# A change to a kernel

A Trainium2 kernel in raw Bass. Each change is traced through the code before it is run; then its result is given, and at the end why.

## The inputs

From the reference program:

~~~python
kernel_name = 'mk_early_fusion_d1_tok_img768_r4_8f9491'
~~~

The reference program's inputs, by name, type and shape:

~~~text
x: float32 [32, 3, 224, 224]
txt: float32 [32, 128, 192]
L0_tok_ln_gamma: float32 [3840]
L0_tok_ln_beta: float32 [3840]
L0_tok_W: float32 [3840, 192]
L0_tok_b: float32 [192]
L0_attn_W_attn: float32 [192, 576]
L0_attn_b_attn: float32 [576]
L0_attn_W_proj: float32 [192, 192]
L0_attn_b_proj: float32 [192]
L0_ffn_switch_w: float32 [192, 8]
L0_ffn_switch_b: float32 [8]
L0_ffn_w1: float32 [8, 192, 768]
L0_ffn_b1: float32 [8, 768]
L0_ffn_w2: float32 [8, 768, 192]
L0_ffn_b2: float32 [8, 192]
~~~

## The kernel

This version passes the check below. Parts that the changes do not touch are left out, as marked.

~~~python
from contextlib import ExitStack
import concourse.bass as bass
from concourse import mybir
F32 = mybir.dt.float32
F32R = mybir.dt.float32r
BF16 = mybir.dt.bfloat16
F16 = mybir.dt.float16
I32 = mybir.dt.int32
ALU = mybir.AluOpType
ACT = mybir.ActivationFunctionType
AX_X = mybir.AxisListType.X
D = 192
HC = D // 2
HEADS, HD = 12, 16
HG = HEADS // 2
EXPERTS, FF = 8, 768
FCH = FF // 128
PIX, PCH = 121, 8
NPATCH, NTXT = 196, 128
T = NPATCH + NTXT
HT = T // 3
ROWS = [HT, HT, HT]
OFF = [0, HT, 2 * HT]
PATCHES = [HT, NPATCH - HT]
LEAD = HT - PATCHES[1]
PADDED = 2 * HT
WIN = 64
QB = 54
PLACE = 200
NBLK = T // QB
KW = QB + WIN - 1
PAD = WIN - 1
VTOK = 2 * QB
VD = HEADS * (HD + 1)
ORDER = [0, 3, 1, 4, 2, 5]
RG = HG // 2
PAIRS = NBLK // 2
GROUPS = 2 * RG
UNITS = PAIRS * RG
# ... lines 40 to 42 left out
VDX = VD + EXPERTS
DX = D + EXPERTS
# ... lines 45 to 49 left out
C_ID = 0
# ... lines 51 to 53 left out
C_EOFF = C_TOK + 3
# ... lines 55 to 61 stand in the diff
M_IX = M_MT + 3 * QB
MASKS = M_IX + KW
def cut(ap):
    return ap.bitcast(F32R)
# ... lines 66 to 68 left out
def build(nc, x, txt, wtok, gam, bet, btok, wattn, battn, wproj, bproj, wsw, bsw, w1, b1, w2, b2, const, numbers, out):
    NB = x.shape[0]
# ... lines 71 to 77 left out
    CW = C_KI + NTP
    with ExitStack() as ctx:
        def sb(name, shape, dt=F32):
            return ctx.enter_context(nc.sbuf_tensor(name, shape, dt))
        def sem(name):
            return ctx.enter_context(nc.semaphore(name))
        cst = sb("cst", [128, CW])
        ident = cst[:, C_ID:C_ID + 128]
        ones = sb("ones", [128, 128])
        onesb = sb("onesb", [128, 128], BF16)
# ... lines 88 to 106 left out
        rec = sb("rec", [128, HEADS])
# ... lines 108 to 118 left out
        OHb = sb("OHb", [128, 3, EXPERTS], BF16)
        POS = sb("POS", [128, 3, EXPERTS])
        SLF = sb("SLF", [128, 3])
        SLI = sb("SLI", [128, 3], I32)
        BASE = sb("BASE", [128, EXPERTS])
# ... lines 124 to 157 left out
        def front(name, shape):
            return front_turn.enter_context(nc.sbuf_tensor(name, shape, F32))
# ... lines 160 to 163 left out
        XTH = front("XTH", [HC + 1, 2, T])
        XTL = front("XTL", [HC, 2, T])
        WAH = front("WAH", [HC + 1, 2, 2 * D])
        WAL = front("WAL", [HC + 1, 2, 2 * D])
# ... lines 168 to 172 left out
        def batch(name, shape, dt=F32):
            return batch_turn.enter_context(nc.sbuf_tensor(name, shape, dt))
# ... lines 175 to 182 left out
        utrib = batch("utrib", [128, 128], BF16)
        mqb = batch("mqb", [2 * QB, 4, KW], BF16)
        MM = batch("MM", [KW + 1, NBLK, 2 * HG, QB], BF16)
# ... lines 186 to 199 left out
        ssq = batch("ssq", [PIX, PADDED])
        H = batch("H", [128, 3, D])
# ... lines 202 to 217 stand in the diff
        PME = batch("PME", [128, EXPERTS, TILES])
# ... lines 219 to 226 left out
        QD = arena[0:HC, 0:4 * T].rearrange("p (s g t) -> p s g t", s=2, g=2)
# ... lines 228 to 245 left out
        ST = banks("ST", [128, RG, 512])
        G = banks("G", [128, 4, 512])
        Y = banks("Y", [128, 512])
# ... lines 249 to 258 left out
        s_exp = sem("s_exp")
# ... lines 260 to 269 stand in the diff
        p_set = sem("p_set")
        p_tok = sem("p_tok")
        p_xt = sem("p_xt")
        p_qkv = sem("p_qkv")
        p_st = sem("p_st")
# ... lines 275 to 277 left out
        p_smax = sem("p_smax")
        p_sw = sem("p_sw")
        p_mt = sem("p_mt")
# ... lines 281 to 286 left out
        a_sq = sem("a_sq")
# ... lines 288 to 293 stand in the diff
        a_yt = sem("a_yt")
# ... lines 295 to 303 left out
        d_xt = sem("d_xt")
# ... lines 305 to 309 left out
        d_norm = sem("d_norm")
        d_h2 = sem("d_h2")
# ... lines 312 to 314 left out
        d_max = sem("d_max")
# ... lines 316 to 322 stand in the diff
        d_tab = sem("d_tab")
# ... lines 324 to 332 left out
        c_back = sem("c_back")
        c_sq = sem("c_sq")
        c_route = sem("c_route")
        c_srch = sem("c_srch")
        c_moe = sem("c_moe")
        g_set = sem("g_set")
        g_we = sem("g_we")
        g_te = sem("g_te")
        g_il = sem("g_il")
# ... lines 342 to 355 left out
                 for c in range(2) for e in range(0, EXPERTS, 2)]
# ... lines 357 to 363 stand in the diff
        @block.sync
        def _(sp):
            def load_txt(i):
                words = txt[bass.ds(i, 1), :, :].rearrange("o t d -> t (o d)")
                sp.dma_start(H[PATCHES[1]:HT, 1, :], words[0:LEAD, :]).then_inc(s_txt, 16)
                sp.dma_start(H[0:HT, 2, :], words[LEAD:NTXT, :]).then_inc(s_txt, 16)
            def load_img(i):
                sp.dma_start(img[:, :, :], x[bass.ds(i, 1), :, :, :].rearrange("o p k n -> p (o k) n")).then_inc(
                    s_img, 16)
# ... lines 373 to 386 left out
            sp.dma_start(WVV[HC:HC + 1, 1, :, 0:HD],
                         battn[2 * D:3 * D].rearrange("(o h d) -> o h d", o=1, d=HD)).then_inc(s_set, 16)
            sp.dma_start(WP[0:HC, :, 0:D], wproj.rearrange("(c k) n -> k c n", c=2)).then_inc(s_set, 16)
            sp.dma_start(WP[HC:HC + 1, 1, 0:D], bproj.rearrange("(o d) -> o d", o=1)).then_inc(s_set, 16)
            sp.dma_start(SBB[:, :], bsw.partition_broadcast(128)).then_inc(s_set, 16)
# ... lines 392 to 412 stand in the diff
                for par, rows, before in ((0, QB, PAD), (1, VTOK, KW - VTOK)):
# ... lines 414 to 431 stand in the diff
            sp.wait_ge(s_pd, 16)
# ... lines 433 to 460 left out
        @block.gpsimd
# ... lines 462 to 468 stand in the diff
            gp.wait_ge(s_cst, 16 * 5)
            for s, place in ((3, WTM2), (4, WTM3)):
                gp.wait_ge(s_ws[s], 16)
                nc.gpsimd.tensor_tensor(place[:, :, :], WS[:, s, :, :], GM[:, s, :].unsqueeze(2).broadcast_to(
                    [PIX, PCH, D]), ALU.mult).then_inc(g_we, 1)
# ... lines 474 to 482 stand in the diff
                    [KW + 1, 2 * HG, QB])).then_inc(g_set, 1)
            gp.wait_ge(g_set, SETS)
# ... lines 485 to 497 left out
            def second(a):
                gp.wait_ge(d_mv2, a + 1)
                nc.gpsimd.tensor_tensor(ve2[:, :], ROW[:, :, DX + 1], epsc[:, :], ALU.add).then_inc(g_e2, 1)
                gp.wait_ge(g_e2, a + 1)
                nc.gpsimd.tensor_tensor(ROW[:, :, DX + 1], ve2[:, :], neghalf[:, :], ALU.pow).then_inc(g_r2, 1)
            def scatter(a):
                gp.wait_ge(d_row, a + 1)
                hold()
                for j in range(3):
                    gp.indirect_dma_start(XS[:, :], bass.IndirectOffsetOnAxis(ap=SLI[0:ROWS[j], j:j + 1], axis=0),
                                          ROW[0:ROWS[j], j, :], None, bounds_check=DUMMY - 1,
                                          oob_is_err=False).then_inc(s_scat, 16)
            def image_low(i):
                gp.wait_ge(a_ih, i + 1)
                if not (isinstance(i, int) and i == 0):
# ... lines 513 to 535 stand in the diff
            def factors(k, u):
                pm, base = RT[:, u, DX + 2:DX + 3], k * KEEP
                gp.wait_ge(d_cmp, k + 1)
                nc.gpsimd.tensor_tensor(at[:, u, :], at[:, u, :], among[:, u, :], ALU.mult).then_inc(g_keep, 1)
# ... lines 540 to 569 left out
        def _(act):
            copy = nc.scalar.copy
            def square(i):
                act.wait_ge(s_img, 16 * (i + 1))
                if not (isinstance(i, int) and i == 0):
                    act.wait_ge(d_sq, i)
                nc.scalar.activation(sq[:, :, :], img[:, :, :], ACT.Square).then_inc(a_sq, 1)
# ... lines 577 to 582 stand in the diff
                if j == 2:
                    act.wait_ge(p_pv, 3 * a + 1)
                elif j == 0 and not (isinstance(a, int) and a == 0):
                    act.wait_ge(p_pv, 3 * a)
                nc.scalar.activation(PR[:, j % 2, :, :, :, :, :].rearrange("p m o g s q -> p m (o g s q)"),
                                     ST[0:KW, :, 0:8 * QB], ACT.Exp).then_inc(a_exp, 1)
            def y_turned(a, j):
# ... lines 590 to 629 stand in the diff
                    act.wait_ge(d_h2, 3 * i)
                act.wait_ge(d_xn, i + 1)
                copy(R[:, :, 0:D], H[:, :, :]).then_inc(a_r, 1)
# ... lines 633 to 669 stand in the diff
            act.wait_ge(d_sw, 1)
            for high, weights in ((WAH, WA), (WVH, WV)):
                for c in range(2):
                    copy(cut(high[0:HC + c, c, :]), weights[0:HC + c, c, :]).then_inc(a_wh, 1)
            act.wait_ge(d_we, 1)
# ... lines 675 to 688 stand in the diff
            act.wait_ge(s_scat, 48 * NB)
# ... lines 690 to 724 left out
        def _(pe):
            mm = nc.tensor.matmul
            def halves(o, lhs, rhs):
                mm(o, lhs(0, HC), rhs(0, HC), start=True, stop=False)
                return mm(o, lhs(1, HC + 1), rhs(1, HC + 1), start=False, stop=True)
            def tokens(i, j, chunks):
# ... lines 731 to 787 stand in the diff
                    mm(ST[0:2 * QB, r, 0:4 * KW], identb[0:2 * QB, 0:2 * QB],
                       mqb[:, 2 * min(u, 1):2 * min(u, 1) + 2, :].unsqueeze(2).broadcast_to([2 * QB, 2, 2, KW]),
                       start=True, stop=True, skip_group_check=True)
                for m in range(4):
                    t, g = 2 * u + m // 2, m % 2
                    for r in range(RG):
                        last = mm(ST[0:2 * QB, r, KW * m:KW * m + KW],
                                  QDb[32 * r:32 * r + 32, g, t, :, :].rearrange("p s q -> p (s q)"),
                                  KTb[32 * r:32 * r + 32, g, QB * t:QB * t + KW],
# ... lines 797 to 818 stand in the diff
                            last = mm(ST[0:KW, r, place:place + 2 * QB], KT[32 * r:32 * r + 32, g, QB * t:QB * t + KW],
                                      QD[32 * r:32 * r + 32, :, g, QB * t:QB * t + QB],
                                      start=False, stop=True, skip_group_check=True)
                last.then_inc(p_st, 1)
            def weighted(a, j):
# ... lines 824 to 920 stand in the diff
            for c in range(2):
# ... lines 922 to 945 left out
            for c in range(2):
                for half in range(2):
                    last = mm(ST[0:HC + c, 1, EXPERTS * c:EXPERTS * (c + 1)], WPT[:, half, c, 0:HC + c],
# ... lines 949 to 960 stand in the diff
            steps = TAU_STEPS + IDX_STEPS
# ... lines 962 to 1031 left out
        def _(dve):
            class Chain:
                def __init__(self, s, base=0):
                    self.s, self.base, self.n = s, base, 0
                def __call__(self, ins):
                    self.n += 1
                    ins.then_inc(self.s, 1)
                    dve.wait_ge(self.s, self.base + self.n)
# ... lines 1040 to 1046 stand in the diff
            v.memset(BASE[:, :], 0.0)
# ... lines 1048 to 1107 left out
            last.then_inc(d_sw, 1)
# ... lines 1109 to 1115 stand in the diff
                v.scalar_tensor_tensor(tvar[:, :, :], patches[:, :, D + 2:D + 3], 1.0 / PATCH_DIM, msq[:, :, :],
                                       ALU.mult, ALU.subtract).then_inc(d_tvar, 1)
# ... lines 1118 to 1138 left out
            def normed(i):
                dve.wait_ge(d_mv, i + 1)
                dve.wait_ge(g_r1, i + 1)
                if not (isinstance(i, int) and i == 0):
                    dve.wait_ge(p_xt, 2 * i)
                for j in range(3):
                    last = v.tensor_scalar(XN[:, j, :], H[:, j, :], MV[:, j, 0:1], rstd1[:, j:j + 1],
                                           ALU.subtract, ALU.mult)
                last.then_inc(d_xn, 1)
            def squares(i):
# ... lines 1149 to 1153 left out
                s(v.tensor_tensor(sq[:, 0:2, :], sq[:, 0:2, :], sq[:, 2:4, :], ALU.add))
# ... lines 1155 to 1182 stand in the diff
                    if not first:
                        dve.wait_ge(s_scat, 48 * a)
# ... lines 1185 to 1191 stand in the diff
                for j in range(3):
# ... lines 1193 to 1226 left out
            def place(a, link):
                dve.wait_ge(a_el, a + 1)
                link(v.tensor_reduce(ES[:, :], EL[:, :, :], AX_X, ALU.add))
# ... lines 1230 to 1238 stand in the diff
                link(v.tensor_reduce(SLF[:, :], POS[:, :, :], AX_X, ALU.add))
# ... lines 1240 to 1243 left out
                v.tensor_scalar(TK[:, :], TK[:, :], float(T), None, ALU.add).then_inc(d_row, 1)
# ... lines 1245 to 1299 stand in the diff
            body(NB + 1, False, False, True, False)
# ... lines 1301 to 1434 left out
def _constants(np, nb, times):
# ... lines 1436 to 1455 left out
    c[:, C_EOFF:C_EOFF + EXPERTS] = e * (nb * T + 128)
# ... lines 1457 to 1462 stand in the diff
# ... lines 1463 to 1465 left out
def kernel(**inputs):
# ... lines 1467 to 1477 left out
    patches = padded[:, cc, yy, xx].reshape(nb, PIX, PCH, NPATCH)
# ... lines 1479 to 1496 left out
~~~

## The check

Each version is built for the chip and then run in the instruction-level simulator with its race detector on. The run must end, and the outputs must be finite and agree with the reference within bounds. A version can fail by a data race, a semaphore race, a deadlock, NaN or inf, wrong values, a read of memory that it has not written, or a refusal by the build. The simulator fills memory that was never written with NaN and refuses most reads of bytes that still belong to an earlier tile.

## Change 1, to the kernel above

~~~diff
--- before.py
+++ after.py
@@ -55,7 +55,8 @@
 C_W8 = C_EOFF + EXPERTS
 C_EI = C_W8 + EXPERTS
 C_CNT = C_EI + EXPERTS
-C_KI = C_CNT + 1
+C_QM = C_CNT + 1
+C_KI = C_QM + 2
 M_UT = 0
 M_MQ = M_UT + 128
 M_MT = M_MQ + 3 * KW
@@ -202,16 +203,14 @@
         R = batch("R", [128, 3, DX])
         TMP = batch("TMP", [HT, 2, D])
         XN = batch("XN", [128, 3, D])
-        QS = batch("QS", [HC, 2, T])
-        QSb = batch("QSb", [HC, 2, T], BF16)
         KT = batch("KT", [HC, 2, PAD + T])
         KTb = batch("KTb", [HC, 2, PAD + T], BF16)
         QDb = batch("QDb", [HC, 2, NBLK, 2, QB], BF16)
         VT = batch("VT", [VTOK, 3, VDX])
         V = batch("V", [KW, NBLK, VD])
-        MX80 = batch("MX80", [2 * QB, 80])
-        M = MX80[:, 0:NBLK * GROUPS].rearrange("p (u t m g) -> p u t m g", u=PAIRS, t=2, m=RG)
-        mT = batch("mT", [NBLK * GROUPS, 2 * QB], BF16)
+        MX80 = batch("MX80", [2 * QB, PAIRS, 80])
+        M = MX80[:, :, 0:2 * GROUPS].rearrange("p u (t m g) -> p u t m g", t=2, m=RG)
+        mT = batch("mT", [2 * GROUPS, PAIRS, 2 * QB], BF16)
         ysb = batch("ysb", [128, 2, D])
         YT = batch("YT", [HC + 1, 2, T])
         ROW = batch("ROW", [128, 3, RW])
@@ -260,10 +259,8 @@
         s_w2 = sem("s_w2")
         s_img = sem("s_img")
         s_txt = sem("s_txt")
-        s_qd = sem("s_qd")
-        s_qdb = sem("s_qdb")
         s_v = sem("s_v")
-        s_mrow = sem("s_mrow")
+        s_mrow = [sem(f"s_mrow{u}") for u in range(PAIRS)]
         s_pd = sem("s_pd")
         s_px = sem("s_px")
         s_scat = sem("s_scat")
@@ -288,6 +285,7 @@
         a_wh = sem("a_wh")
         a_ih = sem("a_ih")
         a_xt = sem("a_xt")
+        a_qb = sem("a_qb")
         a_qk = sem("a_qk")
         a_v = sem("a_v")
         a_exp = sem("a_exp")
@@ -316,7 +314,7 @@
         d_ls = sem("d_ls")
         d_log = sem("d_log")
         d_oh = sem("d_oh")
-        d_mt = sem("d_mt")
+        d_mt = [sem(f"d_mt{u}") for u in range(PAIRS)]
         d_pref = sem("d_pref")
         d_row = sem("d_row")
         d_cn = sem("d_cn")
@@ -357,7 +355,7 @@
         parts += [(W2HL[:, e, :, 0, :], W2HL[:, e, :, 1, :], W2[:, e, :, 1, :]) for e in range(EXPERTS)]
         block = ctx.enter_context(nc.Block())
         SET_LOADS = 9
-        SETS = 8 + NBLK
+        SETS = 6 + NBLK
         SHIFTS = [3, 4, 0, 1, 2]
         EXP_LOADS = 5
         KEEP = 4
@@ -392,21 +390,14 @@
             sp.dma_start(B2[:, :, :], b2.partition_broadcast(128)).then_inc(s_set, 16)
             sp.wait_ge(d_set, 1)
             load_txt(0)
-            def front(i, more):
-                if more:
-                    sp.wait_ge(a_sq, i + 1)
-                    sp.wait_ge(a_ih, i + 1)
-                    sp.wait_ge(g_il, i + 1)
-                    load_img(i + 1)
-                sp.wait_ge(a_qk, 4 * i + 2)
-                for a in range(HG):
-                    sp.dma_start(QDb[HD * a:HD * a + HD, :, :, a % 2, :],
-                                 QSb[HD * a:HD * a + HD, :, :].rearrange("p g (t q) -> p g t q", q=QB)).then_inc(
-                                     s_qdb, 16)
-                if not (isinstance(i, int) and i == 0):
-                    sp.wait_ge(p_st, 3 * i)
-                for a in range(HG):
-                    sp.dma_start(QD[HD * a:HD * a + HD, a % 2, :, :], QS[HD * a:HD * a + HD, :, :]).then_inc(s_qd, 16)
+            def next_img(i):
+                sp.wait_ge(a_sq, i)
+                sp.wait_ge(a_ih, i)
+                sp.wait_ge(g_il, i)
+                load_img(i)
+            def body(i, more, more2):
+                if more2:
+                    next_img(i + 2)
                 if not (isinstance(i, int) and i == 0):
                     sp.wait_ge(p_pv, 3 * i)
                 sp.wait_ge(a_v, 2 * i + 2)
@@ -414,18 +405,22 @@
                     win = V[:, :, :].rearrange("p (s w) d -> p w s d", w=2)
                     sp.dma_start(win[before:KW, par, :, :], VT[0:rows, :, 0:VD]).then_inc(s_v, 16)
                     sp.dma_start(win[0:before, par, 1:3, :], VT[VTOK - before:VTOK, 0:2, 0:VD]).then_inc(s_v, 16)
-                sp.wait_ge(d_mt, i + 1)
-                sp.dma_start(MM[KW:KW + 1, :, :, :].rearrange("o t h q -> o (t h q)").rearrange(
-                    "o (m q) -> o m q", q=2 * QB), mT[:, :]).then_inc(s_mrow, 16)
+                def max_row(u):
+                    sp.wait_ge(d_mt[u], i + 1)
+                    sp.dma_start(MM[KW:KW + 1, 2 * u:2 * u + 2, :, :].rearrange("o t h q -> o (t h q)").rearrange(
+                        "o (m q) -> o m q", q=2 * QB), mT[:, u, :]).then_inc(s_mrow[u], 16)
+                max_row(0)
+                max_row(1)
                 if more:
                     sp.wait_ge(a_r, i + 1)
                     load_txt(i + 1)
-            front(0, NB > 1)
-            if NB > 2:
-                with sp.Fori(1, NB - 1) as i:
-                    front(i, True)
-            if NB > 1:
-                front(NB - 1, False)
+                max_row(2)
+            next_img(1)
+            body(0, True, True)
+            with sp.Fori(1, NB - 2) as i:
+                body(i, True, True)
+            body(NB - 2, True, False)
+            body(NB - 1, False, False)
             sp.wait_ge(d_row, NB)
             sp.dma_start(PD.rearrange("e p g -> p e g"), PME[:, :, :]).then_inc(s_pd, 16)
             sp.dma_start(TX, numbers).then_inc(s_px, 16)
@@ -462,7 +457,6 @@
         def _(gp):
             nc.gpsimd.memset(neghalf[:, :], -0.5).then_inc(g_set, 1)
             nc.gpsimd.memset(epsc[:, :], EPS).then_inc(g_set, 1)
-            nc.gpsimd.memset(QDb[:, :, :, :, :], 0.0).then_inc(g_set, 1)
             nc.gpsimd.memset(KT[:, :, :], 0.0).then_inc(g_set, 1)
             nc.gpsimd.memset(KTb[:, :, :], 0.0).then_inc(g_set, 1)
             nc.gpsimd.memset(V[:, :, :], 1.0).then_inc(g_set, 1)
@@ -474,9 +468,8 @@
             gp.wait_ge(g_we, 2)
             nc.gpsimd.tensor_tensor(WTM2[:, :, :], WTM2[:, :, :], WTM3[:, :, :], ALU.add).then_inc(g_we, 1)
             gp.wait_ge(g_we, 3)
-            nc.gpsimd.memset(QD[:, :, :, :], 0.0).then_inc(g_set, 1)
             nc.gpsimd.memset(YT[HC:HC + 1, :, :], 1.0).then_inc(g_set, 1)
-            gp.wait_ge(g_set, 8)
+            gp.wait_ge(g_set, 6)
             for t in range(NBLK):
                 at_mask = M_MT + QB * min(t, 2)
                 nc.gpsimd.tensor_copy(MM[:, t, :, :], masks[0:KW + 1, at_mask:at_mask + QB].unsqueeze(1).broadcast_to(
@@ -513,23 +506,26 @@
                     gp.wait_ge(p_tok, i)
                 nc.gpsimd.tensor_tensor(cut(imgL[:, :, 0:NPATCH]), img[:, :, :], imgH[:, :, 0:NPATCH],
                                         ALU.subtract).then_inc(g_il, 1)
+            def body(i, back, do_route, more, more2):
+                if do_route:
+                    scatter(i - 2)
+                if back:
+                    second(i - 1)
+                if more:
+                    front(i + 1)
+                if more2:
+                    image_low(i + 2)
             image_low(0)
             front(0)
             image_low(1)
-            front(1)
-            image_low(2)
-            second(0)
-            with gp.Fori(2, NB - 1) as i:
-                front(i)
-                image_low(i + 1)
-                scatter(i - 2)
-                second(i - 1)
-            front(NB - 1)
-            scatter(NB - 3)
-            second(NB - 2)
-            scatter(NB - 2)
-            second(NB - 1)
-            scatter(NB - 1)
+            body(0, False, False, True, True)
+            body(1, True, False, True, True)
+            with gp.Fori(2, NB - 2) as i:
+                body(i, True, True, True, True)
+            body(NB - 2, True, True, True, False)
+            body(NB - 1, True, True, False, False)
+            body(NB, True, True, False, False)
+            body(NB + 1, False, True, False, False)
             for n, (high, low, weights) in enumerate(parts):
                 gp.wait_ge(a_split, n + 1)
                 nc.gpsimd.tensor_tensor(cut(low), weights, high, ALU.subtract).then_inc(g_split, 1)
@@ -577,6 +573,7 @@
             def image_high(i):
                 if not (isinstance(i, int) and i == 0):
                     act.wait_ge(p_tok, i)
+                act.wait_ge(s_img, 16 * (i + 1))
                 copy(cut(imgH[:, :, 0:NPATCH]), img[:, :, :]).then_inc(a_ih, 1)
             def exps(a, j):
                 act.wait_ge(p_st, 3 * a + j + 1)
@@ -590,40 +587,46 @@
                 act.wait_ge(p_yt, 3 * a + j + 1)
                 if j == 0 and not (isinstance(a, int) and a == 0):
                     act.wait_ge(p_proj, 3 * a)
+                place = G[0:HC, 0, :] if j == 0 else ST[0:HC, j - 1, :]
                 for c in range(2):
-                    last = copy(YT[0:HC, c, :].rearrange("p (s j q) -> p s j q", s=2, j=3)[:, :, j, :],
-                                G[0:HC, 0, 128 * c:128 * c + 128].rearrange("p (s q) -> p s q", s=2)[:, :, 0:QB])
+                    last = copy(YT[0:HC, c, 2 * QB * j:2 * QB * j + 2 * QB].rearrange("p (s q) -> p s q", s=2),
+                                place[:, 128 * c:128 * c + 128].rearrange("p (s q) -> p s q", s=2)[:, :, 0:QB])
                 last.then_inc(a_yt, 1)
             def x_turned(i):
                 if not (isinstance(i, int) and i == 0):
                     act.wait_ge(p_qkv, 6 * i)
                 for c in range(2):
                     act.wait_ge(p_xt, 2 * i + c + 1)
-                    copy(cut(XTH[0:HC, c, :]), G[0:HC, 1 + c, 0:T]).then_inc(a_xt, 1)
+                    copy(cut(XTH[0:HC, c, :]), G[0:HC, 2 + c, 0:T]).then_inc(a_xt, 1)
             def queries_keys(i):
                 first = isinstance(i, int) and i == 0
                 if not first:
-                    act.wait_ge(s_qd, 16 * HG * i)
-                    act.wait_ge(s_qdb, 16 * HG * i)
-                for g in range(2):
-                    act.wait_ge(p_qkv, 6 * i + g + 1)
-                    bank = 3 * g
-                    act.mul(QS[:, g, :], G[0:HC, bank, 0:T], HD ** -0.5)
-                    act.mul(QSb[:, g, :], G[0:HC, bank, 0:T], HD ** -0.5).then_inc(a_qk, 1)
+                    act.wait_ge(p_smax, UNITS * i)
                 for g in range(2):
                     act.wait_ge(p_qkv, 6 * i + g + 3)
-                    if g == 0 and not first:
-                        act.wait_ge(p_st, 3 * i)
-                        act.wait_ge(p_smax, UNITS * i)
-                    copy(KT[0:HC, g, PAD:PAD + T], G[0:HC, 1 + g, 0:T])
-                    copy(KTb[:, g, PAD:PAD + T], G[0:HC, 1 + g, 0:T]).then_inc(a_qk, 1)
+                    for w in range(2):
+                        nc.scalar.activation(QDb[:, g, :, w, :], G[0:HC, 2 + g, 0:T].rearrange("p (t q) -> p t q", q=QB),
+                                       ACT.Identity, scale=cst[0:HC, C_QM + w:C_QM + w + 1])
+                for g in range(2):
+                    act.wait_ge(p_qkv, 6 * i + g + 5)
+                    last = copy(KTb[:, g, PAD:PAD + T], G[0:HC, g, 0:T])
+                last.then_inc(a_qb, 1)
+                if not first:
+                    act.wait_ge(p_st, 3 * i)
+                for g in (1, 0):
+                    copy(KT[0:HC, g, PAD:PAD + T], G[0:HC, g, 0:T]).then_inc(a_qk, 1)
+                for g in range(2):
+                    for w in range(2):
+                        last = nc.scalar.activation(QD[:, w, g, :], G[0:HC, 2 + g, 0:T], ACT.Identity,
+                                              scale=cst[0:HC, C_QM + w:C_QM + w + 1])
+                    last.then_inc(a_qk, 1)
             def values(i, n):
                 m0, m1 = ((0, 2), (2, 3))[n]
                 if n == 0 and not (isinstance(i, int) and i == 0):
                     act.wait_ge(s_v, 64 * i)
                     act.wait_ge(d_rx, i)
-                act.wait_ge(p_qkv, 6 * i + n + 5)
-                copy(VT[:, m0:m1, :], G[0:VTOK, (3, 1)[n], 0:(m1 - m0) * VDX].rearrange("p (m d) -> p m d", d=VDX)).then_inc(
+                act.wait_ge(p_qkv, 6 * i + n + 1)
+                copy(VT[:, m0:m1, :], G[0:VTOK, n, 0:(m1 - m0) * VDX].rearrange("p (m d) -> p m d", d=VDX)).then_inc(
                     a_v, 1)
             def residual(i, back):
                 if back:
@@ -633,37 +636,30 @@
             def router_exp(a):
                 act.wait_ge(d_ls, a + 1)
                 nc.scalar.activation(EL[:, :, :], LS[:, :, :], ACT.Exp).then_inc(a_el, 1)
-            def body(i, front, back, route, more):
+            def body(i, front, back, route, more, more2):
                 b, c = i - 1, i - 2
-                if back:
-                    exps(b, 0)
-                if more and back:
-                    square(i + 1)
-                if back:
-                    exps(b, 1)
-                if more and back:
-                    image_high(i + 1)
-                if back:
-                    exps(b, 2)
-                    y_turned(b, 0)
                 if front:
                     x_turned(i)
-                    queries_keys(i)
-                if more and not back:
+                if more:
                     square(i + 1)
-                    image_high(i + 1)
+                if front:
+                    values(i, 0)
+                    values(i, 1)
                 if back:
                     y_turned(b, 1)
+                    y_turned(b, 2)
                 if route:
                     router_exp(c)
                 if front:
-                    values(i, 0)
-                if back:
-                    y_turned(b, 2)
+                    queries_keys(i)
+                    residual(i, back)
+                    exps(i, 0)
+                if more2:
+                    image_high(i + 2)
                 if front:
-                    values(i, 1)
-                    residual(i, back)
-            act.wait_ge(s_img, 16)
+                    exps(i, 1)
+                    exps(i, 2)
+                    y_turned(i, 0)
             image_high(0)
             act.wait_ge(d_set, 1)
             act.wait_ge(s_set, 16 * SET_LOADS)
@@ -675,14 +671,15 @@
             copy(cut(WEH[:, :, :]), WE[:, :, :]).then_inc(a_wh, 1)
             act.wait_ge(g_set, SETS)
             square(0)
-            body(0, True, False, False, True)
-            body(1, True, True, False, True)
-            body(2, True, True, True, True)
-            with act.Fori(3, NB - 1) as i:
-                body(i, True, True, True, True)
-            body(NB - 1, True, True, True, False)
-            body(NB, False, True, True, False)
-            body(NB + 1, False, False, True, False)
+            image_high(1)
+            body(0, True, False, False, True, True)
+            body(1, True, True, False, True, True)
+            with act.Fori(2, NB - 2) as i:
+                body(i, True, True, True, True, True)
+            body(NB - 2, True, True, True, True, False)
+            body(NB - 1, True, True, True, False, False)
+            body(NB, False, True, True, False, False)
+            body(NB + 1, False, False, True, False, False)
             act.wait_ge(s_exp, 16 * EXP_LOADS)
             act.wait_ge(s_set, 16 * SET_LOADS)
             act.wait_ge(d_row, NB)
@@ -731,57 +728,61 @@
                 if j == 0 and chunks[0] == 0:
                     pe.wait_ge(g_il, i + 1)
                     if not (isinstance(i, int) and i == 0):
-                        pe.wait_ge(a_v, 2 * i - 1)
+                        pe.wait_ge(a_qk, 4 * i - 3)
                 for k in chunks:
                     for a, w in ((imgH, WEH), (imgH, WEL), (imgL, WEH)):
-                        mm(G[0:HT, 3, PLACE * j:PLACE * j + D + 2], cut(a[:, k, HT * j:HT * j + HT]), cut(w[:, k, :]),
+                        mm(G[0:HT, 1, PLACE * j:PLACE * j + D + 2], cut(a[:, k, HT * j:HT * j + HT]), cut(w[:, k, :]),
                            start=(k == 0 and a is imgH and w is WEH), stop=(k == PCH - 1 and a is imgL))
             def patch_squares(i):
                 pe.wait_ge(d_sq, i + 1)
                 for j in range(2):
-                    last = mm(G[0:HT, 3, PLACE * j + D + 2:PLACE * j + D + 3], ssq[:, HT * j:HT * j + HT],
+                    last = mm(G[0:HT, 1, PLACE * j + D + 2:PLACE * j + D + 3], ssq[:, HT * j:HT * j + HT],
                               cst[0:PIX, C_CNT:C_CNT + 1], start=True, stop=True)
                 last.then_inc(p_tok, 1)
             def x_turn(i, back):
                 pe.wait_ge(d_tok, i + 1)
                 pe.wait_ge(d_xn, i + 1)
                 if not (isinstance(i, int) and i == 0):
-                    pe.wait_ge(a_v, 2 * i)
+                    pe.wait_ge(a_qk, 4 * i)
+                    if not (isinstance(i, int) and i == 1):
+                        pe.wait_ge(d_h2, 3 * (i - 1))
                 for c in range(2):
                     for j in range(3):
-                        last = nc.tensor.transpose(G[0:HC, 1 + c, OFF[j]:OFF[j] + ROWS[j]],
+                        last = nc.tensor.transpose(G[0:HC, 2 + c, OFF[j]:OFF[j] + ROWS[j]],
                                                    XN[0:ROWS[j], j, c * HC:(c + 1) * HC],
                                                    ident[0:ROWS[j], 0:ROWS[j]])
                     last.then_inc(p_xt, 1)
             SPLIT = [(XTH, 0, c, HC + c) for c in range(2)] + [(XTH, 1, c, HC + c) for c in range(2)] + [
                 (XTL, 0, c, HC) for c in range(2)]
-            def project_qk(i, back):
-                pe.wait_ge(a_xt, 2 * i + 2)
-                for n in range(4):
-                    bank = (0, 3, 1, 2)[n]
-                    if n == 0 and back:
+            def project_qk(i, n):
+                bank = (2, 3, 0, 1)[n]
+                if n == 0:
+                    pe.wait_ge(d_xt, 2 * i + 2)
+                if n >= 2:
+                    pe.wait_ge(a_v, 2 * i + n - 1)
+                for m, (xs, part, c, r) in enumerate(SPLIT):
+                    last = mm(G[0:HC, bank, 0:T], cut((WAH, WAL)[part][0:r, c, HC * n:HC * n + HC]),
+                              cut(xs[0:r, c, :]), start=(m == 0), stop=(m == len(SPLIT) - 1))
+                last.then_inc(p_qkv, 1)
+            def project_v(i, m, back):
+                if m == 0:
+                    pe.wait_ge(a_xt, 2 * i + 2)
+                    if back:
                         pe.wait_ge(a_yt, 3 * (i - 1) + 1)
-                    for m, (xs, part, c, r) in enumerate(SPLIT):
-                        if n == 0 and xs is XTL:
-                            pe.wait_ge(d_xt, 2 * i + c + 1)
-                        last = mm(G[0:HC, bank, 0:T], cut((WAH, WAL)[part][0:r, c, HC * n:HC * n + HC]),
-                                  cut(xs[0:r, c, :]), start=(m == 0), stop=(m == len(SPLIT) - 1))
-                    last.then_inc(p_qkv, 1)
-            def project_v(i, m):
-                n = m // 2
-                pe.wait_ge(a_qk, 4 * i + 2 + n)
                 for k, (xs, part, c, r) in enumerate(SPLIT):
-                    last = mm(G[0:VTOK, (3, 1)[n], VDX * (m % 2):VDX * (m % 2) + VDX],
+                    if m == 0 and xs is XTL:
+                        pe.wait_ge(d_xt, 2 * i + c + 1)
+                    last = mm(G[0:VTOK, m // 2, VDX * (m % 2):VDX * (m % 2) + VDX],
                               cut(xs[0:r, c, VTOK * m:VTOK * (m + 1)]), cut((WVH, WVL)[part][0:r, c, :]),
                               start=(k == 0), stop=(k == len(SPLIT) - 1))
                 if m > 0:
                     last.then_inc(p_qkv, 1)
             def maxima(i, u, back):
                 if u == 0:
-                    pe.wait_ge(s_qdb, 16 * HG * (i + 1))
-                    pe.wait_ge(a_qk, 4 * i + 4)
+                    pe.wait_ge(a_qb, i + 1)
                     if back:
                         pe.wait_ge(a_exp, 3 * i)
+                        pe.wait_ge(a_yt, 3 * i)
                 for r in range(RG):
                     if u > 0:
                         pe.wait_ge(d_max, UNITS * i + RG * (u - 1) + r + 1)
@@ -797,22 +798,28 @@
                                   start=False, stop=True, skip_group_check=True)
                         if m == 3:
                             last.then_inc(p_smax, 1)
-            def max_turn(i):
-                pe.wait_ge(d_max, UNITS * i + UNITS)
-                nc.tensor.transpose(ST[0:80, 1, 0:2 * QB], MX80[:, :], ident[0:2 * QB, 0:2 * QB]).then_inc(p_mt, 1)
+            def max_turn(i, u, route):
+                pe.wait_ge(d_max, UNITS * i + RG * (u + 1))
+                if u > 0:
+                    pe.wait_ge(d_mt[u - 1], i + 1)
+                elif route:
+                    pe.wait_ge(d_pref, i - 1)
+                elif not (isinstance(i, int) and i == 0):
+                    pe.wait_ge(d_norm, 3 * i)
+                nc.tensor.transpose(Y[0:80, 0:2 * QB], MX80[:, u, :], ident[0:2 * QB, 0:2 * QB]).then_inc(p_mt, 1)
             def scores(a, j):
                 if j == 0:
-                    pe.wait_ge(s_qd, 16 * HG * (a + 1))
-                    pe.wait_ge(s_mrow, 16 * (a + 1))
+                    pe.wait_ge(a_qk, 4 * a + 4)
                     pe.wait_ge(d_max, UNITS * a + UNITS)
                 else:
                     pe.wait_ge(a_exp, 3 * a + j)
+                pe.wait_ge(s_mrow[j], 16 * (a + 1))
                 for r in range(RG):
                     mm(ST[0:KW, r, 0:8 * QB], identx[:, :],
-                       MM[:, j:NBLK:PAIRS, 4 * r:4 * r + 4, :].rearrange("p t h q -> p t (h q)"),
+                       MM[:, 2 * j:2 * j + 2, 4 * r:4 * r + 4, :].rearrange("p t h q -> p t (h q)"),
                        start=True, stop=True, skip_group_check=True)
                 for s in range(2):
-                    t = j + PAIRS * s
+                    t = 2 * j + s
                     for g in range(2):
                         for r in range(RG):
                             place = 2 * QB * (2 * s + g)
@@ -824,97 +831,89 @@
                 pe.wait_ge(a_exp, 3 * a + j + 1)
                 if j == 0:
                     pe.wait_ge(s_v, 64 * (a + 1))
+                    pe.wait_ge(d_mt[2], a + 1)
                 if not (j == 0 and isinstance(a, int) and a == 0):
                     pe.wait_ge(d_norm, 3 * a + j)
                 for h in range(HEADS):
                     for s in range(2):
                         last = mm(Y[64 * s:64 * s + QB, (HD + 1) * h:(HD + 1) * (h + 1)],
                                   PR[:, j % 2, h % HG // 2, s, h // HG, h % 2, :],
-                                  V[:, j + PAIRS * s, (HD + 1) * h:(HD + 1) * (h + 1)],
+                                  V[:, 2 * j + s, (HD + 1) * h:(HD + 1) * (h + 1)],
                                   start=True, stop=True)
                 last.then_inc(p_pv, 1)
             def y_turn(a, j):
                 pe.wait_ge(d_norm, 3 * a + j + 1)
+                if j == 0 and not (isinstance(a, int) and a == 0):
+                    pe.wait_ge(d_h2, 3 * a - 2)
+                place = G[0:HC, 0, :] if j == 0 else ST[0:HC, j - 1, :]
                 for c in range(2):
-                    last = nc.tensor.transpose(G[0:HC, 0, 128 * c:128 * c + 118], ysb[0:118, j % 2, c * HC:(c + 1) * HC],
+                    last = nc.tensor.transpose(place[:, 128 * c:128 * c + 118], ysb[0:118, j % 2, c * HC:(c + 1) * HC],
                                                ident[0:118, 0:118])
                 last.then_inc(p_yt, 1)
-            def project_out(a, j, front, route):
-                if j == 0:
-                    pe.wait_ge(a_yt, 3 * a + 3)
-                    if route:
-                        pe.wait_ge(d_pref, a)
-                if j == 2 and front:
-                    pe.wait_ge(a_v, 2 * (a + 1) + 2)
-                halves(G[0:ROWS[j], (2, 0, 1)[j], 0:DX], lambda c, r: YT[0:r, c, OFF[j]:OFF[j] + ROWS[j]],
+            def project_out(a, j, front):
+                pe.wait_ge(a_yt, 3 * a + j + 1)
+                if front:
+                    pe.wait_ge(a_qk, 4 * (a + 1) + 2 + j)
+                halves(G[0:ROWS[j], (0, 2, 3)[j], 0:DX], lambda c, r: YT[0:r, c, OFF[j]:OFF[j] + ROWS[j]],
                        lambda c, r: WP[0:r, c, :]).then_inc(p_proj, 1)
-            def prefixes(a):
-                pe.wait_ge(d_h2, 3 * a + 3)
+            def prefixes(a, last_one):
+                if not last_one:
+                    pe.wait_ge(d_norm, 3 * a + 6)
                 pe.wait_ge(d_oh, a + 1)
                 for j in range(3):
                     for m in range(j):
-                        mm(G[:, 2, 8 * j:8 * j + 8], onesb[0:ROWS[m], :], OHb[0:ROWS[m], m, :],
+                        mm(Y[:, 8 * j:8 * j + 8], onesb[0:ROWS[m], :], OHb[0:ROWS[m], m, :],
                            start=(m == 0), stop=False)
-                    mm(G[:, 2, 8 * j:8 * j + 8], utrib[0:ROWS[j], :], OHb[0:ROWS[j], j, :], start=(j == 0), stop=True)
+                    mm(Y[:, 8 * j:8 * j + 8], utrib[0:ROWS[j], :], OHb[0:ROWS[j], j, :], start=(j == 0), stop=True)
                 for j in range(3):
-                    last = mm(G[:, 2, 24:32], onesb[0:ROWS[j], :], OHb[0:ROWS[j], j, :], start=(j == 0), stop=(j == 2))
+                    last = mm(Y[:, 24:32], onesb[0:ROWS[j], :], OHb[0:ROWS[j], j, :], start=(j == 0), stop=(j == 2))
                 last.then_inc(p_pref, 1)
-            def body(i, front, back, route):
+            def body(i, front, back, route, more):
                 b, c = i - 1, i - 2
-                if front:
-                    tokens(i, 0, range(0, 2))
-                if back:
-                    max_turn(b)
-                if front:
-                    tokens(i, 0, range(2, PCH))
-                    tokens(i, 1, range(0, 4))
-                if back:
-                    scores(b, 0)
-                if front:
-                    tokens(i, 1, range(4, PCH))
-                    patch_squares(i)
-                if back:
-                    scores(b, 1)
-                    weighted(b, 0)
-                    scores(b, 2)
-                    weighted(b, 1)
-                    if not (isinstance(b, int) and b == 0):
-                        pe.wait_ge(d_h2, 3 * b)
-                    y_turn(b, 0)
                 if front:
                     x_turn(i, back)
                 if back:
                     weighted(b, 2)
                 if front:
-                    project_qk(i, back)
+                    for m in range(3):
+                        project_v(i, m, back)
                 if back:
-                    if front:
-                        pe.wait_ge(a_qk, 4 * i + 1)
-                    else:
-                        pe.wait_ge(a_yt, 3 * b + 1)
                     y_turn(b, 1)
-                if front:
-                    project_v(i, 0)
-                if route:
-                    if front:
-                        pe.wait_ge(a_qk, 4 * i + 4)
-                    prefixes(c)
-                if front:
-                    maxima(i, 0, back)
-                    project_v(i, 1)
-                if back:
-                    pe.wait_ge(a_yt, 3 * b + 2)
                     y_turn(b, 2)
                 if front:
+                    project_qk(i, 0)
+                if route:
+                    prefixes(c, not back)
+                if front:
+                    for n in range(1, 4):
+                        project_qk(i, n)
+                    maxima(i, 0, back)
+                if more:
+                    tokens(i + 1, 0, range(0, 6))
+                if front:
+                    max_turn(i, 0, route)
                     maxima(i, 1, back)
-                    project_v(i, 2)
-                if back:
-                    project_out(b, 0, front, route)
+                if more:
+                    tokens(i + 1, 0, range(6, PCH))
+                    tokens(i + 1, 1, range(0, 3))
                 if front:
+                    max_turn(i, 1, route)
                     maxima(i, 2, back)
                 if back:
-                    project_out(b, 1, front, route)
-                    project_out(b, 2, front, route)
+                    for j in range(3):
+                        project_out(b, j, front)
+                if front:
+                    scores(i, 0)
+                    max_turn(i, 2, route)
+                if more:
+                    tokens(i + 1, 1, range(3, PCH))
+                    patch_squares(i + 1)
+                if front:
+                    scores(i, 1)
+                    weighted(i, 0)
+                    scores(i, 2)
+                    weighted(i, 1)
+                    y_turn(i, 0)
             pe.wait_ge(s_cst, 16 * 5)
             pe.wait_ge(d_set, 1)
             pe.wait_ge(s_sw, 16)
@@ -949,12 +948,16 @@
                               WV[0:HC, half, VD:VDX], start=(half == 0), stop=(half == 1))
             last.then_inc(p_sw, 1)
             pe.wait_ge(d_sw, 3)
-            body(0, True, False, False)
-            body(1, True, True, False)
-            with pe.Fori(2, NB) as i:
-                body(i, True, True, True)
-            body(NB, False, True, True)
-            body(NB + 1, False, False, True)
+            for j in range(2):
+                tokens(0, j, range(0, PCH))
+            patch_squares(0)
+            body(0, True, False, False, True)
+            body(1, True, True, False, True)
+            with pe.Fori(2, NB - 1) as i:
+                body(i, True, True, True, True)
+            body(NB - 1, True, True, True, False)
+            body(NB, False, True, True, False)
+            body(NB + 1, False, False, True, False)
             with pe.Fori(0, TAU_STEPS + IDX_STEPS) as n:
                 pe.wait_ge(d_cn, n + 1)
                 mm(TX2[:, 0, 0:1], blkh[:, :], CN[:, :], start=True, stop=True).then_inc(p_cnt, 1)
@@ -1040,7 +1043,7 @@
             v = nc.vector
             FRONT, BACK, ROUTE = 4, 4, 13
             v.memset(H[:, :, :], 0.0)
-            v.memset(MX80[:, :], 0.0)
+            v.memset(MX80[:, :, :], 1.0)
             v.memset(ones[:, :], 1.0)
             v.memset(ROW[:, :, :], 0.0)
             v.memset(Y[:, :], 1.0)
@@ -1109,7 +1112,7 @@
             def front(i):
                 link = Chain(c_front, i * FRONT)
                 first = isinstance(i, int) and i == 0
-                patches = G[0:HT, 3, 0:2 * PLACE].rearrange("p (j d) -> p j d", j=2)
+                patches = G[0:HT, 1, 0:2 * PLACE].rearrange("p (j d) -> p j d", j=2)
                 dve.wait_ge(p_tok, i + 1)
                 link(v.tensor_scalar(negmu[:, :, :], patches[:, :, D:D + 1], -1.0 / PATCH_DIM, None, ALU.mult))
                 link(v.tensor_tensor(msq[:, :, :], negmu[:, :, :], negmu[:, :, :], ALU.mult))
@@ -1155,28 +1158,28 @@
                 v.tensor_tensor(ssq[:, 0:NPATCH], sq[:, 0, :], sq[:, 1, :], ALU.add).then_inc(d_sq, 1)
             def maxima(i, u):
                 first = isinstance(i, int) and i == 0
-                if u == 0 and not first:
-                    dve.wait_ge(p_mt, i)
+                if not first:
+                    dve.wait_ge(p_mt, 3 * (i - 1) + u + 1)
                 for r in range(RG):
                     dve.wait_ge(p_smax, UNITS * i + RG * u + r + 1)
                     v.tensor_reduce(M[:, u, :, r, :],
                                     ST[0:2 * QB, r, 0:4 * KW].rearrange("p (t g k) -> p t g k", t=2, g=2),
                                     AX_X, ALU.max, negate=True).then_inc(d_max, 1)
-            def max_rows(i):
-                dve.wait_ge(p_mt, i + 1)
+            def max_rows(i, u):
+                dve.wait_ge(p_mt, 3 * i + u + 1)
                 if not (isinstance(i, int) and i == 0):
-                    dve.wait_ge(s_mrow, 16 * i)
-                v.tensor_copy(mT[:, :], ST[0:NBLK * GROUPS, 1, 0:2 * QB]).then_inc(d_mt, 1)
+                    dve.wait_ge(s_mrow[u], 16 * i)
+                v.tensor_copy(mT[:, u, :], Y[0:2 * GROUPS, 0:2 * QB]).then_inc(d_mt[u], 1)
             def normalise(a, j, link):
                 dve.wait_ge(p_pv, 3 * a + j + 1)
                 if j == 2:
                     dve.wait_ge(p_yt, 3 * a + 1)
                 elif j == 0 and not (isinstance(a, int) and a == 0):
                     dve.wait_ge(p_yt, 3 * a)
-                yv = Y[:, 0:HEADS * (HD + 1)].rearrange("p (h d) -> p h d", h=HEADS)
-                link(v.reciprocal(rec[:, :], yv[:, :, HD]))
-                v.tensor_tensor(ysb[:, j % 2, :].rearrange("p (h d) -> p h d", h=HEADS), yv[:, :, 0:HD],
-                                rec[:, :].unsqueeze(2).broadcast_to([128, HEADS, HD]), ALU.mult).then_inc(d_norm, 1)
+                yv = Y[0:118, 0:HEADS * (HD + 1)].rearrange("p (h d) -> p h d", h=HEADS)
+                link(v.reciprocal(rec[0:118, :], yv[:, :, HD]))
+                v.tensor_tensor(ysb[0:118, j % 2, :].rearrange("p (h d) -> p h d", h=HEADS), yv[:, :, 0:HD],
+                                rec[0:118, :].unsqueeze(2).broadcast_to([118, HEADS, HD]), ALU.mult).then_inc(d_norm, 1)
             def second(a, j):
                 first = isinstance(a, int) and a == 0
                 if j == 0:
@@ -1185,7 +1188,7 @@
                     dve.wait_ge(a_r, a + 1)
                     dve.wait_ge(d_rx, a + 1)
                 dve.wait_ge(p_proj, 3 * a + j + 1)
-                v.tensor_tensor(ROW[0:ROWS[j], j, 0:DX], G[0:ROWS[j], (2, 0, 1)[j], 0:DX], R[0:ROWS[j], j, :],
+                v.tensor_tensor(ROW[0:ROWS[j], j, 0:DX], G[0:ROWS[j], (0, 2, 3)[j], 0:DX], R[0:ROWS[j], j, :],
                                 ALU.add).then_inc(d_h2, 1)
             def second_statistics(a, link):
                 dve.wait_ge(d_h2, 3 * a + 3)
@@ -1230,9 +1233,9 @@
                 link(v.reciprocal(ROW[:, :, DX + 2], ES[:, :]))
                 dve.wait_ge(p_pref, a + 1)
                 dve.wait_ge(d_oh, a + 1)
-                link(v.tensor_tensor(POS[:, :, :], G[:, 2, 0:24].rearrange("p (j e) -> p j e", j=3),
+                link(v.tensor_tensor(POS[:, :, :], Y[:, 0:24].rearrange("p (j e) -> p j e", j=3),
                                      per_expert(BASE[:, :]), ALU.add))
-                v.tensor_tensor(BASE[:, :], BASE[:, :], G[:, 2, 24:32], ALU.add).then_inc(d_pref, 1)
+                v.tensor_tensor(BASE[:, :], BASE[:, :], Y[:, 24:32], ALU.add).then_inc(d_pref, 1)
                 dve.wait_ge(d_pref, a + 1)
                 link(v.tensor_tensor(POS[:, :, :], POS[:, :, :], per_expert(cst[:, C_EOFF:C_EOFF + 8]), ALU.add))
                 link(v.tensor_tensor(POS[:, :, :], POS[:, :, :], OH[:, :, :], ALU.mult))
@@ -1245,55 +1248,53 @@
                 dve.wait_ge(d_row, a + 1)
             def body(i, do_front, back, do_route, more):
                 b, c = i - 1, i - 2
-                link, rlink = Chain(c_back, b * BACK), Chain(c_route, c * ROUTE)
-                if do_front:
-                    front(i)
-                if back:
-                    normalise(b, 0, link)
-                if do_front:
-                    normed(i)
-                if back:
-                    normalise(b, 1, link)
+                link, rlink = Chain(c_back, b * BACK + 2 if back else 0), Chain(c_route, c * ROUTE)
                 if do_front:
                     x_low(i)
                 if back:
                     normalise(b, 2, link)
                 if do_route:
                     route(c, rlink)
+                    place(c, rlink)
+                    assert rlink.n == ROUTE
                 if more:
                     squares(i + 1)
-                if do_route:
-                    place(c, rlink)
-                    assert rlink.n == ROUTE
                 if do_front:
                     maxima(i, 0)
+                    max_rows(i, 0)
                     maxima(i, 1)
-                if back:
-                    second(b, 0)
-                if do_front:
+                    max_rows(i, 1)
                     maxima(i, 2)
                 if back:
-                    second(b, 1)
-                    second(b, 2)
+                    for j in range(3):
+                        second(b, j)
                 if do_front:
-                    max_rows(i)
+                    max_rows(i, 2)
                 if back:
                     second_statistics(b, link)
-                    assert link.n == BACK
                 if do_front:
                     residual_logits(i)
+                if more:
+                    front(i + 1)
+                if do_front:
+                    normalise(i, 0, link)
+                if more:
+                    normed(i + 1)
+                if do_front:
+                    normalise(i, 1, link)
             def x_low(i):
                 for c in range(2):
                     dve.wait_ge(a_xt, 2 * i + c + 1)
                     if c == 0 and not (isinstance(i, int) and i == 0):
                         dve.wait_ge(p_qkv, 6 * i)
-                    v.tensor_tensor(cut(XTL[:, c, :]), G[0:HC, 1 + c, 0:T], XTH[0:HC, c, :], ALU.subtract).then_inc(
+                    v.tensor_tensor(cut(XTL[:, c, :]), G[0:HC, 2 + c, 0:T], XTH[0:HC, c, :], ALU.subtract).then_inc(
                         d_xt, 1)
             squares(0)
+            front(0)
+            normed(0)
             body(0, True, False, False, True)
             body(1, True, True, False, True)
-            body(2, True, True, True, True)
-            with dve.Fori(3, NB - 1) as i:
+            with dve.Fori(2, NB - 1) as i:
                 body(i, True, True, True, True)
             body(NB - 1, True, True, True, False)
             body(NB, False, True, True, False)
@@ -1457,6 +1458,8 @@
     c[:, C_W8:C_W8 + EXPERTS] = EXPERTS - e
     c[:, C_EI:C_EI + EXPERTS] = e
     c[0:PIX, C_CNT] = times
+    for w in range(2):
+        c[:, C_QM + w] = (p[:, 0] // HD % 2 == w) * HD ** -0.5
     c[:, C_KI:] = np.arange(n_tiles)
     return np.concatenate([m, c], 1)
 def _numbers(np, nb):
~~~

### Trace

1. Hunks in order.
- C_QM adds two const columns; C_KI shifts by 2.
- QS and QSb go; MX80 becomes [108,3,80], M takes 12 columns per u, mT becomes [12,3,108].
- s_qd and s_qdb go; s_mrow and d_mt become lists of three; a_qb is new.
- SETS falls from 8+NBLK to 6+NBLK.
- SP: next_img runs two ahead; there is one max_row DMA per u.
- Pool: the QDb and QD memsets go; the bodies are regrouped.
- ACT: masked Identity writes of QDb and QD, bank moves, new order.
- PE: tokens to G bank 1, x_turn to banks 2/3, max_turn and prefixes to Y, y_turn j=1,2 to ST, t=2j+s.
- DVE: MX80 memset 1.0, 118-row normalise, per-u max_rows, new order and chain base.
- Constants fill C_QM.

2. Head masks. Column w holds `(p[:, 0] // HD % 2 == w) * HD ** -0.5`: partitions 0-15 have w=0 live, 16-31 w=1. The removed DMAs put head a in slot a%2, the same placement. Both w and both g are written over all T=324 columns, so no byte relies on the removed memsets. ACT reads cst after `act.wait_ge(g_set, SETS)`, and Pool passes `gp.wait_ge(s_cst, 16 * 5)` before its last g_set increments. Remaining g_set increments are neghalf, epsc, KT, KTb, V, YT = 6, plus 6 for MM: 12 = SETS.

3. Max row layout. ST partitions are (s,q), 108 of them; M row index is (t,r,g), 12 of them. The DMA views MM[KW, 2u:2u+2] as 1296 elements = 12 rows of 108, so h = 4r+2g+s. scores reads `4 * r:4 * r + 4` over t=2j,2j+1 and places 108*(2s+g); QD supplies (s,q). Indices agree. weighted uses V[2j+s], and YT columns 108j to 108j+107 are exactly the tokens of project_out j. So `pe.wait_ge(a_yt, 3 * a + j + 1)` suffices for each j.

4. Can the gap rows 54-63 of Y produce inf? normalise takes reciprocals of rows 0-117, and weighted fills only 0-53 and 64-117. prefixes writes Y[:,0:32] in all rows, and column 16 can hold count 0. Order on PE in body i: weighted(b,2), prefixes(c), then max_turn(i,0..2), which writes Y[0:80, 0:108] from MX80. Columns 12-79 of MX80 hold 1.0, so gap rows return to 1.0 before weighted(i,0). Columns past 107 keep the memset of Y. In body NB, prefixes follows weighted(NB-1,2) and waits d_norm 3(NB-2)+6 = 3NB. Gap rows therefore stay finite.

5. Who protects Y between readers? max_turn(i,0) waits d_pref i-1 when route, after place(i-2); without route it waits d_norm 3i. u=1,2 wait d_mt[u-1] at i+1. weighted(i,0) waits d_mt[2] at i+1. For the last prefixes(NB-1), d_oh NB comes from route(NB-1), behind place(NB-2) and its d_pref wait on DVE. Each pair is ordered.

6. G banks. Bank 1: project_v m=2 follows x_turn's d_tok wait; project_qk n=3 waits a_v 2i+2; tokens(i+1) waits a_qk 4i+1, the KT g=1 copy, issued first by `for g in (1, 0)`. No other bank 1 matmul falls between the token pieces, so PSUM start flags do not break the sum. The Trainium skill's PSUM page says a start clears the bits of the whole bank; token j=0 is complete before j=1 starts.
Banks 2/3: x_turn(2) waits a_qk 8 and d_h2 3, covering second(0). project_out j=1,2 wait a_qk 4i+3, 4i+4.
Bank 0: project_v waits a_yt 3(i-1)+1; project_qk n=2 waits a_v 2i+1; project_out j=0 waits a_qk 4i+2; y_turn(a,0) waits d_h2 3a-2, which is second(a-1,0).
In body NB, project_out(NB-1,1) follows y_turn's d_norm waits, which come after second(NB-2) in the DVE queue. The VectorE queue is strict FIFO per the skill's PSUM page.

7. ST. y_turn(b,1) and (b,2) use banks 0 and 1 after weighted(b,2) waited a_exp 3b+3. maxima(i,0) waits a_exp 3i and a_yt 3i. scores(i,0) waits d_max 9i+9. No overlap remains.

8. SBUF reuse. QDb and KTb rewrite after p_smax 9i; QD and KT after p_st 3i; MX80[:,u] after p_mt 3(i-1)+u+1; mT[:,u] after s_mrow[u] 16i. The MM row of image i follows p_mt 3i+u+1, which PE issues after scores(i-1). ysb slot 0 at j=2 waits p_yt 3a+1. maxima waits a_qb i+1, set by the last KTb copy behind the QDb writes. The bytes are owned.

9. Deadlock. Start: image_high(0), square(0), next_img(1), squares(0), tokens(0) to p_tok 1, then image_high(1). Middle, i=5: SP next_img(7) needs a_sq 7, given by square(6) after x_turned(5); it needs nothing later from SP. max_row(2) sits behind `sp.wait_ge(a_r, i + 1)`; residual(5) needs d_h2 15 from project_out(4), which PE issues before scores(5,0) and whose waits are a_yt 13..15 and a_qk 22..24. The s_scat 240 wait of second(4,0) needs scatter(3), first in Pool body 5, fed by place(3) earlier on DVE. Does Pool front(6) stall normed(6)? It follows second(4), fed by second_statistics(4), also earlier on DVE. image_low(7) needs image_high(7), after exps(5,0) and p_tok 7, set before scores(5,1). A cycle does not form.

10. Chain base. Body i base is 4b+2: normalise(b,2) gives 4b+3, statistics 4b+4, normalise(i,0) 4b+5, normalise(i,1) 4b+6 = 4i+2. The next body starts there. Body 0 uses base 0 and ends at 2. p_qkv counts: project_v gives 6i+1, 6i+2; qk gives 6i+3..6i+6, matching values and queries_keys.

11. Space and legality. QS and QSb release 3888 bytes per partition; MX80 adds 640, mT 432, cst 8. Net semaphores rise by 3. Identity with a [96,1] scale is an ACT form the skill describes. The interiors of hold and Pool front are left out.

12. The riskiest new access is max_turn's use of Y between prefixes and weighted; `elif route: pe.wait_ge(d_pref, i - 1)`, `pe.wait_ge(d_mt[2], a + 1)` and the 1.0 memset close it. No step left a fault, so the forecast is a pass, with the unshown lines as the residue.

Verdict before the run: it passes the check (chance of passing: 83 in 100).

### Result

The version passed the check.

## Why change 1 passed

A near version produced NaN or inf:

~~~text
NonfiniteError: rec has 960 nonfinite elements, 3.90625%
~~~

From that version to this one:

~~~diff
--- before.py
+++ after.py
@@ -1044,5 +1044,5 @@
             FRONT, BACK, ROUTE = 4, 4, 13
             v.memset(H[:, :, :], 0.0)
-            v.memset(MX80[:, :, :], 0.0)
+            v.memset(MX80[:, :, :], 1.0)
             v.memset(ones[:, :], 1.0)
             v.memset(ROW[:, :, :], 0.0)
@@ -1177,8 +1177,8 @@
                 elif j == 0 and not (isinstance(a, int) and a == 0):
                     dve.wait_ge(p_yt, 3 * a)
-                yv = Y[:, 0:HEADS * (HD + 1)].rearrange("p (h d) -> p h d", h=HEADS)
-                link(v.reciprocal(rec[:, :], yv[:, :, HD]))
-                v.tensor_tensor(ysb[:, j % 2, :].rearrange("p (h d) -> p h d", h=HEADS), yv[:, :, 0:HD],
-                                rec[:, :].unsqueeze(2).broadcast_to([128, HEADS, HD]), ALU.mult).then_inc(d_norm, 1)
+                yv = Y[0:118, 0:HEADS * (HD + 1)].rearrange("p (h d) -> p h d", h=HEADS)
+                link(v.reciprocal(rec[0:118, :], yv[:, :, HD]))
+                v.tensor_tensor(ysb[0:118, j % 2, :].rearrange("p (h d) -> p h d", h=HEADS), yv[:, :, 0:HD],
+                                rec[0:118, :].unsqueeze(2).broadcast_to([118, HEADS, HD]), ALU.mult).then_inc(d_norm, 1)
             def second(a, j):
                 first = isinstance(a, int) and a == 0
~~~

`max_turn` now transposes into Y, which `normalise` inverts. Each turn writes `Y[0:80, 0:2 * QB]` from the 80 columns of `MX80[:, u, :]`. Only columns 0-11 are maxima; 12-79 carry the memset value, so Y rows 12-79 receive it. `weighted` overwrites rows 0-53 and 64-117, never 54-63, yet the reciprocal spans all 118 rows.

In the near version that value is 0.0. Denominators sit at columns 17h+16; six, 16 to 101, lie below 108. Ten rows times six give 60 infinities in rec. The message fits a count over the operand broadcast 16 times: 60 × 16 = 960, and 960 of 128 × 192 is 3.90625%. `v.memset(MX80[:, :, :], 1.0)` prevents this, and each image's turns also restore 1.0 over what `prefixes` left in those rows. The cause follows from the code; the count confirms it.

The bound `Y[0:118, ...]` cannot cure rows 54-63. It keeps rows 118-127 out, where `prefixes` writes counts that may be 0; that bound alone was not run. In the kernel before the change the zero memset was harmless, since `max_turn` wrote ST and `max_rows` read only `ST[0:NBLK * GROUPS, 1, ...]`. Order on Y is kept by waits, the `d_pref`, `d_norm` and `d_mt` waits among them.

On a chip. No chip run of this version is shown, and a pass in the simulator leaves that open.

The trace in hindsight. The forecast was right. Step 4 decided it: it asked whether gap rows 54-63 could give inf, and closed that with the 1.0 columns of MX80, which the near run confirms. Step 5 ordered the users of Y.

Step 9 is false in "The s_scat 240 wait of second(4,0)": `48 * a` with a=4 is 192, which scatter(0) to scatter(3) supply at 48 each; the absence of a cycle is unaffected.

Step 10's statistics count rests on a left-out body, supported by BACK = 4. Step 11 left the interiors of hold and Pool front open. The pass settles these for the simulator.

To carry over. When a matmul or transpose moves into a PSUM bank that another stage inverts, check what its padding columns write into rows the later producer never overwrites, and whether the inverted span includes those rows.
